# A change to a kernel

A Trainium2 kernel in Tile for eight cores. Each change is traced through the code before it is run; then its result is given, and at the end why.

## The inputs

From the reference program:

~~~python
kernel_name = 'mk_prb_d1_jaxref_r4_5be171'
~~~

The reference program's inputs, by name, type and shape, before any split over the cores:

~~~text
L0_attn_x: bfloat16 [8, 512, 256]
L0_attn_WQ: bfloat16 [256, 256]
L0_attn_WK: bfloat16 [256, 256]
L0_attn_WV: bfloat16 [256, 256]
L0_attn_WO: bfloat16 [256, 256]
L0_ffn_Wq: bfloat16 [16, 256, 64]
L0_ffn_Wk: bfloat16 [16, 256, 64]
L0_ffn_Wv: bfloat16 [16, 8, 256, 64]
L0_ffn_Wo: bfloat16 [16, 8, 64, 256]
L0_ffn_Wsel_v: bfloat16 [16, 8, 256]
L0_ffn_Wsel_o: bfloat16 [16, 8, 256]
L0_ffn_ln1_g: bfloat16 [256]
L0_ffn_ln1_b: bfloat16 [256]
L0_ffn_ln2_g: bfloat16 [256]
L0_ffn_ln2_b: bfloat16 [256]
L0_ffn_W1: bfloat16 [256, 1024]
L0_ffn_b1: bfloat16 [1024]
L0_ffn_W2: bfloat16 [1024, 256]
L0_ffn_b2: bfloat16 [256]
~~~

## The kernel

This version passes the check below. Lines that stand in the diff are not repeated here, as marked.

~~~python
import numpy as np
import concourse.bass as bass
import concourse.tile as tile
from concourse import mybir
from concourse.masks import make_identity
FP32 = mybir.dt.float32
BF16 = mybir.dt.bfloat16
ACT = mybir.ActivationFunctionType
ALU = mybir.AluOpType
AX = mybir.AxisListType
SHIFT = 16.0
def input_shard_spec():
    return {"L0_attn_x": (("core_a", "core_b", "hbm"), None, None)}
def _rope_tables():
    half = 16
    inv = 10000.0 ** (-np.arange(half, dtype=np.float64) / half)
    ang = np.arange(512, dtype=np.float64)[None, :] * inv[:, None]
    cos = np.tile(np.cos(ang), (8, 1)).astype(np.float32)
    sin = np.tile(np.sin(ang), (8, 1)).astype(np.float32)
    return cos, sin
def kernel(tc, ins, outs):
    nc = tc.nc
    out = outs[0]
    x_d = ins["L0_attn_x"]
    cos_np, sin_np = _rope_tables()
    cos_d = nc.inline_tensor(cos_np, name="rope_cos")
    sin_d = nc.inline_tensor(sin_np, name="rope_sin")
    from contextlib import ExitStack
    with ExitStack() as es:
        def sb(name, bufs=1):
            return es.enter_context(tc.sbuf_pool(name=name, bufs=bufs))
# ... lines 32 to 43 stand in the diff
        early_es = ExitStack()
        early = early_es.enter_context(tc.sbuf_pool(name="early", bufs=1))
        early2 = early_es.enter_context(tc.sbuf_pool(name="early2", bufs=2))
        psA = es.enter_context(tc.psum_pool(name="psA", bufs=1))
        ps2 = es.enter_context(tc.psum_pool(name="ps2", bufs=2))
        def ld(out_, in_):
            return nc.sync.dma_start(out=out_, in_=in_)
        ident = const.tile([128, 128], BF16, name="ident")
        make_identity(nc, ident[:])
        ones = const.tile([128, 64], BF16, name="ones")
        nc.gpsimd.memset(ones[:], 1.0)
        tie = const.tile([128, 32, 8], FP32, name="tie")
        for e in range(8):
            nc.gpsimd.memset(tie[:, :, e], -1e-6 * e)
        epsb = const.tile([128, 1], FP32, name="epsb")
        nc.gpsimd.memset(epsb[:], 1e-5)
        shb = const.tile([128, 1], FP32, name="shb")
        nc.gpsimd.memset(shb[:], -SHIFT)
        nc.scalar.preload_act_table_set("natural_log_exp_and_others")
        xs = act.tile([128, 4, 256], BF16, name="xs")
        ld(xs[:], x_d[0].rearrange("(t p) d -> p t d", p=128))
        wsel = wts.tile([128, 2, 256], BF16, name="wsel")
        ld(wsel[:, 0, :], ins["L0_ffn_Wsel_v"].rearrange("h e d -> (h e) d"))
        ld(wsel[:, 1, :], ins["L0_ffn_Wsel_o"].rearrange("h e d -> (h e) d"))
        wk = early.tile([128, 16, 2, 64], BF16, name="wk")
        wq = early.tile([128, 16, 2, 64], BF16, name="wq")
        for w_, n_ in ((wq, "L0_ffn_Wq"), (wk, "L0_ffn_Wk")):
            ld(w_[:].rearrange("a h j p -> a h (j p)"),
               ins[n_].rearrange("h (a j) p -> a h (j p)", j=2))
        wqr = early.tile([128, 2, 4, 256], BF16, name="wqr")
        wkr = early.tile([128, 2, 4, 256], BF16, name="wkr")
        for eng, wr, w_ in ((nc.vector, wkr, wk), (nc.gpsimd, wqr, wq)):
            for part in range(2):
                eng.tensor_copy(wr[:, :, part, :].rearrange("a j (h i) -> a j h i", h=16),
                                w_[:, :, :, 16 * part:16 * part + 16].rearrange("a h j i -> a j h i"))
            eng.tensor_copy(wr[:, :, 2:4, :].rearrange("a j c m -> a j (c m)").rearrange("a j (h i) -> a j h i", h=16),
                            w_[:, :, :, 32:64].rearrange("a h j i -> a j h i"))
        cos = const.tile([128, 512], BF16, name="cos")
        sin = const.tile([128, 512], BF16, name="sin")
        nc.gpsimd.dma_start(out=cos[:], in_=cos_d[:])
        nc.gpsimd.dma_start(out=sin[:], in_=sin_d[:])
        wv_t = {}
        def load_wv(h):
            t = wvp.tile([128, 8, 128], BF16, name="wv")
            ld(t[:], ins["L0_ffn_Wv"][h].rearrange("e (a j) p -> a e (j p)", j=2))
            wv_t[h] = t
        load_wv(0)
        load_wv(1)
        w1q = wts.tile([128, 2, 256], BF16, name="w1q")
        w1k = wts.tile([128, 2, 256], BF16, name="w1k")
        w1v = wts.tile([128, 2, 256], BF16, name="w1v")
        for w_, n_ in ((w1q, "L0_attn_WQ"), (w1k, "L0_attn_WK"), (w1v, "L0_attn_WV")):
            ld(w_[:], ins[n_].rearrange("(a j) c -> a j c", j=2))
        w1o = wts.tile([128, 4, 256], BF16, name="w1o")
        nc.gpsimd.memset(w1o[:], 0.0)
        wo_src = ins["L0_attn_WO"].rearrange("(g i r) c -> i r g c", g=4, i=4, r=16)
        for i in range(4):
            ld(w1o[32 * i:32 * i + 16, :, :], wo_src[i])
        w1qp = wts.tile([128, 2, 16, 32], BF16, name="w1qp")
        w1kp = wts.tile([128, 2, 16, 32], BF16, name="w1kp")
# ... lines 104 to 109 stand in the diff
            mv = small.tile([128, 2], FP32, name="bmv")
            nc.vector.bn_aggr(out=mv[:], in_=st[:])
            lg = small.tile([128, 1], FP32, name="blg")
            nc.scalar.activation(out=lg[:], in_=mv[:, 1:2], func=ACT.Ln, bias=epsb[:])
            rs = small.tile([128, 1], FP32, name="brs")
            nc.scalar.activation(out=rs[:], in_=lg[:], func=ACT.Exp, scale=-0.5)
            return mv, rs
        xn = act.tile([128, 4, 256], FP32, name="xn")
        xT = act.tile([128, 2, 512], BF16, name="xT")
        xTl = act.tile([128, 2, 512], BF16, name="xTl")
        wselT = wts.tile([128, 2, 256], BF16, name="wselT")
        pw = ps2.tile([128, 2, 256], BF16, name="Y")
        for g in range(2):
            for j in range(2):
                nc.tensor.transpose(pw[:, j, 128 * g:128 * g + 128], wsel[:, g, j::2], ident[:])
        nc.vector.tensor_copy(wselT[:], pw[:])
        for t in range(4):
            mv, rs = ln_stats(xs[:, t, :])
            nc.vector.tensor_scalar(out=xn[:, t, :], in0=xs[:, t, :], scalar1=mv[:, 0:1], scalar2=rs[:],
                                    op0=ALU.subtract, op1=ALU.mult)
            xhi = work.tile([128, 256], BF16, name="xhi")
            xlo = work.tile([128, 256], BF16, name="xlo")
            nc.vector.tensor_copy(xhi[:], xn[:, t, :])
            nc.vector.tensor_sub(xlo[:], xn[:, t, :], xhi[:])
            pt = ps2.tile([128, 2, 2, 128], BF16, name="S")
            for k, src in ((0, xhi), (1, xlo)):
                for j in range(2):
                    nc.tensor.transpose(pt[:, k, j, :], src[:, j::2], ident[:])
            nc.vector.tensor_copy(xT[:, :, 128 * t:128 * t + 128], pt[:, 0])
# ... lines 139 to 144 stand in the diff
            ts = slice(128 * t, 128 * t + 128)
            n = 0
            for src in (xT, xTl):
                for j in range(2):
# ... lines 149 to 193 stand in the diff
                t2 = early2.tile([128, 512], BF16, name="t2")
                ra = early2.tile([128, 512], BF16, name="ra")
                rb = early2.tile([128, 512], BF16, name="rb")
                nc.vector.tensor_mul(t1[:], A[:], cos[:])
                nc.vector.tensor_mul(t2[:], B[:], sin[:])
                nc.vector.tensor_sub(ra[:], t1[:], t2[:])
                t3 = early2.tile([128, 512], BF16, name="t1")
                t4 = early2.tile([128, 512], BF16, name="t2")
                nc.vector.tensor_mul(t3[:], A[:], sin[:])
                nc.vector.tensor_mul(t4[:], B[:], cos[:])
# ... lines 204 to 283 stand in the diff
                ld(wo[64 * hh:64 * hh + 64], ins["L0_ffn_Wo"][2 * c + hh].rearrange("e p d -> p e d"))
            gbs = []
            for eh in range(2):
                gb = gbp.tile([128, 4, 512], BF16, name="gb")
                for hh in range(2):
                    h = 2 * c + hh
                    ld(gb[64 * hh:64 * hh + 64].rearrange("p e s -> p (e s)"),
# ... lines 291 to 426 stand in the diff
            inc = cc.remote_dma_broadcast_einops(every[:], yo[:].rearrange("p t d -> p (t d)"), remote_sem=recv,
                                                 repeat="R p f -> S p R f")
            cc.wait_inc(recv, inc, acquire=[every[:]])
        ev = every[:].rearrange("p r (t d) -> p r t d", t=4)
        for r in range(8):
            ld(out[r].rearrange("(t p) d -> p t d", p=128), ev[:, r])
~~~

## The check

Each version is built for the chip and then run in the instruction-level simulator with its race detector on. The run must end, and the outputs must be finite and agree with the reference within bounds. A version can fail by a data race, a semaphore race, a deadlock, NaN or inf, wrong values, a read of memory that it has not written, or a refusal by the build. The simulator fills memory that was never written with NaN and refuses most reads of bytes that still belong to an earlier tile. Tile gives a tile its slot at its first write; tiles of one tag take their slots in the order in which the code first writes them, while other ready work may be reordered; a deadlock over slots is found when the kernel is built.

## Change 1, to the kernel above

~~~diff
--- before.py
+++ after.py
@@ -32,12 +32,12 @@
         const = sb("const")
         wts = sb("wts")
         act = sb("act")
-        wvp = sb("wvp", 3)
+        wvp = sb("wvp", 5)
         wop = sb("wop", 2)
         gbp = sb("gbp", 3)
         work = sb("work", 2)
         ypool = sb("ypool", 2)
-        vpool = sb("vpool", 2)
+        vpool = sb("vpool", 3)
         ppool = sb("ppool", 2)
         small = sb("small", 4)
         dram = es.enter_context(tc.tile_pool(name="dram", bufs=1, space=bass.MemoryType.DRAM))
@@ -104,6 +104,9 @@
         for wp, w_ in ((w1qp, w1q), (w1kp, w1k)):
             nc.gpsimd.memset(wp[:], 0.0)
             nc.gpsimd.tensor_copy(wp[:, :, :, 0:16], w_[:].rearrange("a j (h r) -> a j h r", h=16))
+        man = tc.manual_schedule(engines={mybir.EngineType.PE, mybir.EngineType.Activation, mybir.EngineType.DVE,
+                                          mybir.EngineType.Pool})
+        man.__enter__()
         def ln_stats(src_ap):
             st = small.tile([128, 6], FP32, name="bst")
             nc.vector.bn_stats(out=st[:], in_=src_ap)
@@ -139,6 +142,33 @@
             nc.scalar.copy(xTl[:, :, 128 * t:128 * t + 128], pt[:, 1])
         gv = act.tile([128, 4, 128], FP32, name="gv")
         go = act.tile([128, 4, 128], BF16, name="go")
+        logit_o = act.tile([128, 4, 16, 8], FP32, name="logit_o")
+        def gate(t, g, dst, pl):
+            if g == 0:
+                l = early2.tile([128, 16, 8], FP32, name="gl")
+                nc.vector.tensor_add(l[:], pl[:, 0], tie[:, 0:16, :])
+                nc.vector.tensor_add(logit_o[:, t], pl[:, 1], tie[:, 0:16, :])
+                l = l[:]
+            else:
+                l = logit_o[:, t]
+            m1 = small.tile([128, 16, 1], FP32, name="gm1")
+            nc.vector.reduce_max(m1[:], l, axis=AX.X)
+            k1 = early2.tile([128, 16, 8], FP32, name="gk1")
+            nc.vector.tensor_tensor(k1[:], l, m1[:].to_broadcast([128, 16, 8]), op=ALU.is_ge)
+            l2 = early2.tile([128, 16, 8], FP32, name="gl2")
+            nc.vector.scalar_tensor_tensor(l2[:], k1[:], -1e30, l, op0=ALU.mult, op1=ALU.add)
+            m2 = small.tile([128, 16, 1], FP32, name="gm2")
+            nc.vector.reduce_max(m2[:], l2[:], axis=AX.X)
+            k2 = early2.tile([128, 16, 8], FP32, name="gk2")
+            nc.vector.tensor_tensor(k2[:], l, m2[:].to_broadcast([128, 16, 8]), op=ALU.is_ge)
+            ex = early2.tile([128, 128], FP32, name="gex")
+            nc.scalar.activation(out=ex[:], in_=l.rearrange("p h e -> p (h e)"), func=ACT.Exp, scale=-1.0)
+            nc.gpsimd.tensor_scalar(out=ex[:], in0=ex[:], scalar1=1e18, scalar2=None, op0=ALU.min)
+            l1p = early2.tile([128, 128], FP32, name="gl1p")
+            nc.scalar.activation(out=l1p[:], in_=ex[:], func=ACT.Ln, bias=1.0)
+            sg = early2.tile([128, 128], FP32, name="gsg")
+            nc.scalar.activation(out=sg[:], in_=l1p[:], func=ACT.Exp, scale=-1.0)
+            nc.vector.tensor_mul(dst[:, t, :], sg[:], k2[:].rearrange("p h e -> p (h e)"))
         lg_ps = []
         for t in range(4):
             pl = ps2.tile([128, 2, 16, 8], FP32, name="S")
@@ -149,45 +179,37 @@
                     nc.tensor.matmul(pl[:].rearrange("p a h e -> p (a h e)"), src[:, j, ts], wselT[:, j, :],
                                      start=(n == 0), stop=(n == 3))
                     n += 1
-            for g, dst in ((0, gv), (1, go)):
-                l = early2.tile([128, 16, 8], FP32, name="gl")
-                nc.vector.tensor_add(l[:], pl[:, g], tie[:, 0:16, :])
-                m1 = small.tile([128, 16, 1], FP32, name="gm1")
-                nc.vector.reduce_max(m1[:], l[:], axis=AX.X)
-                k1 = early2.tile([128, 16, 8], FP32, name="gk1")
-                nc.vector.tensor_tensor(k1[:], l[:], m1[:].to_broadcast([128, 16, 8]), op=ALU.is_ge)
-                l2 = early2.tile([128, 16, 8], FP32, name="gl2")
-                nc.vector.scalar_tensor_tensor(l2[:], k1[:], -1e30, l[:], op0=ALU.mult, op1=ALU.add)
-                m2 = small.tile([128, 16, 1], FP32, name="gm2")
-                nc.vector.reduce_max(m2[:], l2[:], axis=AX.X)
-                k2 = early2.tile([128, 16, 8], FP32, name="gk2")
-                nc.vector.tensor_tensor(k2[:], l[:], m2[:].to_broadcast([128, 16, 8]), op=ALU.is_ge)
-                ex = early2.tile([128, 128], FP32, name="gex")
-                nc.scalar.activation(out=ex[:], in_=l[:].rearrange("p h e -> p (h e)"), func=ACT.Exp, scale=-1.0)
-                nc.gpsimd.tensor_scalar(out=ex[:], in0=ex[:], scalar1=1e18, scalar2=None, op0=ALU.min)
-                l1p = early2.tile([128, 128], FP32, name="gl1p")
-                nc.scalar.activation(out=l1p[:], in_=ex[:], func=ACT.Ln, bias=1.0)
-                sg = early2.tile([128, 128], FP32, name="gsg")
-                nc.scalar.activation(out=sg[:], in_=l1p[:], func=ACT.Exp, scale=-1.0)
-                nc.vector.tensor_mul(dst[:, t, :], sg[:], k2[:].rearrange("p h e -> p (h e)"))
+            lg_ps.append(pl)
+            gate(t, 0, gv, pl)
         goT = act.tile([128, 512], BF16, name="goT")
-        pg = ps2.tile([128, 512], BF16, name="S")
-        for t in range(4):
-            nc.tensor.transpose(pg[:, 128 * t:128 * t + 128], go[:, t, :], ident[:])
-        nc.scalar.copy(goT[:], pg[:])
         goT_d = dram.tile([128, 512], BF16, name="goT_d")
-        ld(goT_d[:], goT[:])
+        def emit_go():
+            for t in range(4):
+                gate(t, 1, go, None)
+            pg = ps2.tile([128, 512], BF16, name="S")
+            for t in range(4):
+                nc.tensor.transpose(pg[:, 128 * t:128 * t + 128], go[:, t, :], ident[:])
+            nc.scalar.copy(goT[:], pg[:])
+            ld(goT_d[:], goT[:])
         qk_d = [dram.tile([16, 64, 512], BF16, name=f"qk_d{i}") for i in range(2)]
-        for qi, w_ in ((1, wkr), (0, wqr)):
+        kT = act.tile([128, 8, 512], BF16, name="kT")
+        qT = act.tile([128, 8, 512], BF16, name="qT")
+        flip = [0]
+        def proj_bank():
+            flip[0] ^= 1
+            return ps2.tile([128, 512], FP32, name="Y") if flip[0] else psA.tile([128, 512], FP32, name="PV" if flip[0] else "SM")
+        def proj(lhs, rhs, dst):
+            pp = proj_bank()
+            for j in range(2):
+                nc.tensor.matmul(pp[:], lhs(j), rhs(j), start=(j == 0), stop=(j == 1))
+            nc.scalar.copy(dst, pp[:])
+        for qi, w_, dstT in ((1, wkr, kT), (0, wqr, qT)):
+            dv = qk_d[qi][:].rearrange("(c h) p s -> (h p) c s", h=2)
             for a in range(2):
                 ab = []
                 for part in range(2):
-                    pp = ps2.tile([128, 512], FP32, name="Y")
-                    for j in range(2):
-                        nc.tensor.matmul(pp[:], w_[:, j, part, 128 * a:128 * a + 128], xT[:, j, :],
-                                         start=(j == 0), stop=(j == 1))
                     e = early2.tile([128, 512], BF16, name=f"ro{part}")
-                    nc.scalar.copy(e[:], pp[:])
+                    proj(lambda j: w_[:, j, part, 128 * a:128 * a + 128], lambda j: xT[:, j, :], e[:])
                     ab.append(e)
                 A, B = ab
                 t1 = early2.tile([128, 512], BF16, name="t1")
@@ -204,80 +226,104 @@
                 nc.vector.tensor_add(rb[:], t3[:], t4[:])
                 ld(qk_d[qi][8 * a:8 * a + 8, 0:16, :], ra[:])
                 ld(qk_d[qi][8 * a:8 * a + 8, 16:32, :], rb[:])
-            for a in range(4):
-                pp = ps2.tile([128, 512], FP32, name="Y")
-                for j in range(2):
-                    nc.tensor.matmul(pp[:], w_[:, j, 2 + a // 2, 128 * (a % 2):128 * (a % 2) + 128], xT[:, j, :],
-                                     start=(j == 0), stop=(j == 1))
-                e = early2.tile([128, 512], BF16, name="pas")
-                nc.scalar.copy(e[:], pp[:])
-                ld(qk_d[qi][4 * a:4 * a + 4, 32:64, :], e[:])
-        kT = act.tile([128, 8, 512], BF16, name="kT")
-        qT = act.tile([128, 8, 512], BF16, name="qT")
-        ld(kT[:], qk_d[1][:].rearrange("(c h) p s -> (h p) c s", h=2))
-        ld(qT[:], qk_d[0][:].rearrange("(c h) p s -> (h p) c s", h=2))
+                for a2 in (2 * a, 2 * a + 1):
+                    e = early2.tile([128, 512], BF16, name="pas")
+                    proj(lambda j: w_[:, j, 2 + a2 // 2, 128 * (a2 % 2):128 * (a2 % 2) + 128], lambda j: xT[:, j, :], e[:])
+                    ld(qk_d[qi][4 * a2:4 * a2 + 4, 32:64, :], e[:])
+                ld(dstT[:, 4 * a:4 * a + 4, :], dv[:, 4 * a:4 * a + 4, :])
+        QT1 = act.tile([128, 4, 512], BF16, name="QT1")
+        KT1 = act.tile([128, 4, 512], BF16, name="KT1")
+        V1 = act.tile([128, 4, 16, 32], BF16, name="V1")
+        o1T = act.tile([128, 4, 512], BF16, name="o1T")
+        nc.gpsimd.memset(V1[:], 0.0)
+        for g in range(4):
+            for dst, wp in ((KT1, w1kp), (QT1, w1qp)):
+                proj(lambda j: wp[:, j, 4 * g:4 * g + 4, :], lambda j: xT[:, j, :], dst[:, g, :])
+        for t in range(4):
+            pp = proj_bank()
+            for j in range(2):
+                nc.tensor.matmul(pp[:, 0:256], xT[:, j, 128 * t:128 * t + 128], w1v[:, j, :],
+                                 start=(j == 0), stop=(j == 1))
+            nc.scalar.copy(V1[:, t, :, 0:16], pp[:, 0:256].rearrange("p (h r) -> p h r", h=16))
+        emit_go()
         early_es.close()
         late = es.enter_context(tc.sbuf_pool(name="late", bufs=1, reuse_waits="tile"))
         ogpool = es.enter_context(tc.sbuf_pool(name="ogpool", bufs=3, reuse_waits="tile"))
-        accs = [psA.tile([128, 2, 256], FP32, name=f"acc{i}") for i in range(2)]
         def softmax_norm(pv, sm, dst):
             L = work.tile([128, 512], FP32, name="L")
             nc.scalar.activation(out=L[:], in_=sm[:], func=ACT.Ln)
             nc.scalar.activation(out=L[:], in_=L[:], func=ACT.Exp, scale=-1.0)
             nc.vector.tensor_mul(dst, pv[:], L[:])
-        def v_stage(c):
-            vt = vpool.tile([128, 4, 2, 64], BF16, name="vt")
-            for t in range(4):
-                ts = slice(128 * t, 128 * t + 128)
-                yg = ypool.tile([128, 2, 512], BF16, name="yg")
-                for hh in range(2):
-                    h = 2 * c + hh
-                    y = ps2.tile([128, 512], FP32, name="Y")
-                    for j in range(2):
-                        nc.tensor.matmul(y[:], xT[:, j, ts], wv_t[h][:, :, 64 * j:64 * j + 64],
-                                         start=(j == 0), stop=(j == 1))
-                    nc.vector.tensor_tensor(
-                        yg[:, hh, :].rearrange("p (e q) -> p e q", e=8), y[:].rearrange("p (e q) -> p e q", e=8),
-                        gv[:, t, 8 * h:8 * h + 8].unsqueeze(2).to_broadcast([128, 8, 64]), op=ALU.mult)
-                a1 = ypool.tile([128, 2, 256], BF16, name="a1")
-                nc.vector.tensor_add(a1[:], yg[:, :, 0:256], yg[:, :, 256:512])
-                a2 = ypool.tile([128, 2, 128], BF16, name="a2")
-                nc.vector.tensor_add(a2[:], a1[:, :, 0:128], a1[:, :, 128:256])
-                nc.vector.tensor_add(vt[:, t], a2[:, :, 0:64], a2[:, :, 64:128])
-            return vt
-        def attn_stage(c, vt):
-            P = ppool.tile([128, 2, 4, 512], BF16, name="P", tag="P")
-            for t in range(4):
-                for hh in range(2):
-                    s = ps2.tile([128, 512], FP32, name="S")
-                    nc.tensor.matmul(s[:], kT[64 * hh:64 * hh + 64, c, 128 * t:128 * t + 128],
-                                     qT[64 * hh:64 * hh + 64, c, :], start=True, stop=True)
-                    nc.scalar.activation(out=P[:, hh, t, :], in_=s[:], func=ACT.Exp, scale=0.125, bias=shb[:])
+        vts = {}
+        def v_unit(c, t):
+            if t == 0:
+                vts[c] = vpool.tile([128, 4, 2, 64], BF16, name="vt")
+            vt = vts[c]
+            ts = slice(128 * t, 128 * t + 128)
+            yg = ypool.tile([128, 2, 512], BF16, name="yg")
+            for hh in range(2):
+                h = 2 * c + hh
+                y = ps2.tile([128, 512], FP32, name="Y")
+                for j in range(2):
+                    nc.tensor.matmul(y[:], xT[:, j, ts], wv_t[h][:, :, 64 * j:64 * j + 64],
+                                     start=(j == 0), stop=(j == 1))
+                nc.vector.tensor_tensor(
+                    yg[:, hh, :].rearrange("p (e q) -> p e q", e=8), y[:].rearrange("p (e q) -> p e q", e=8),
+                    gv[:, t, 8 * h:8 * h + 8].unsqueeze(2).to_broadcast([128, 8, 64]), op=ALU.mult)
+            a1 = ypool.tile([128, 2, 256], BF16, name="a1")
+            nc.vector.tensor_add(a1[:], yg[:, :, 0:256], yg[:, :, 256:512])
+            a2 = ypool.tile([128, 2, 128], BF16, name="a2")
+            nc.vector.tensor_add(a2[:], a1[:, :, 0:128], a1[:, :, 128:256])
+            nc.vector.tensor_add(vt[:, t], a2[:, :, 0:64], a2[:, :, 64:128])
+        Ps = {}
+        def s_unit(c, t):
+            if t == 0:
+                Ps[c] = ppool.tile([128, 2, 4, 512], BF16, name="P", tag="P")
+            P = Ps[c]
+            ss = []
+            for hh in range(2):
+                s_ = ps2.tile([128, 512], FP32, name="S")
+                nc.tensor.matmul(s_[:], kT[64 * hh:64 * hh + 64, c, 128 * t:128 * t + 128],
+                                 qT[64 * hh:64 * hh + 64, c, :], start=True, stop=True)
+                ss.append(s_)
+            for hh in range(2):
+                nc.scalar.activation(out=P[:, hh, t, :], in_=ss[hh][:], func=ACT.Exp, scale=0.125, bias=shb[:])
+        oTs = {}
+        def pv_unit(c):
+            P, vt = Ps[c], vts[c]
             pv = psA.tile([128, 512], FP32, name="PV")
             sm = psA.tile([128, 512], FP32, name="SM")
             for t in range(4):
                 for hh in range(2):
-                    nc.tensor.matmul(pv[64 * hh:64 * hh + 64, :], vt[:, t, hh, :], P[:, hh, t, :],
+                    nc.tensor.matmul(sm[64 * hh:64 * hh + 64, :], ones[:], P[:, hh, t, :],
                                      start=(t == 0), stop=(t == 3))
             for t in range(4):
                 for hh in range(2):
-                    nc.tensor.matmul(sm[64 * hh:64 * hh + 64, :], ones[:], P[:, hh, t, :],
+                    nc.tensor.matmul(pv[64 * hh:64 * hh + 64, :], vt[:, t, hh, :], P[:, hh, t, :],
                                      start=(t == 0), stop=(t == 3))
             oT = work.tile([128, 512], BF16, name="oT")
             softmax_norm(pv, sm, oT[:])
-            return oT
-        def o_stage(c, oT, wo, gb):
-            for eh in range(2):
-                og = ogpool.tile([128, 4, 512], BF16, name="og")
+            oTs[c] = oT
+        ogs = {}
+        def og_unit(c, eh, es_):
+            if (c, eh) not in ogs:
+                ogs[c, eh] = ogpool.tile([128, 4, 512], BF16, name="og")
+            og = ogs[c, eh]
+            for e in es_:
+                eng = nc.gpsimd if e == 3 else nc.vector
+                eng.tensor_mul(og[:, e, :], oTs[c][:], wos[c][1][eh][:, e, :])
+        accs = []
+        def o_unit(c, eh, ts_=range(4)):
+            og, wo = ogs[c, eh], wos[c][0]
+            if not accs:
+                accs.extend(psA.tile([128, 2, 256], FP32, name=f"acc{i}") for i in range(2))
+            for t in ts_:
                 for e in range(4):
-                    eng = nc.gpsimd if e == 3 else nc.vector
-                    eng.tensor_mul(og[:, e, :], oT[:], gb[eh][:, e, :])
-                for t in range(4):
-                    for e in range(4):
-                        nc.tensor.matmul(accs[t // 2][:, t % 2, :], og[:, e, 128 * t:128 * t + 128],
-                                         wo[:, 4 * eh + e, :],
-                                         start=(c == 0 and eh == 0 and e == 0 and t % 2 == 0),
-                                         stop=(c == 7 and eh == 1 and e == 3), skip_group_check=True)
+                    nc.tensor.matmul(accs[t // 2][:, t % 2, :], og[:, e, 128 * t:128 * t + 128],
+                                     wo[:, 4 * eh + e, :],
+                                     start=(c == 0 and eh == 0 and e == 0 and t % 2 == 0),
+                                     stop=(c == 7 and eh == 1 and e == 3), skip_group_check=True)
+        wos = {}
         def load_wo(c):
             wo = wop.tile([128, 8, 256], BF16, name="wo")
             for hh in range(2):
@@ -291,136 +337,166 @@
                        goT_d[8 * h + 4 * eh:8 * h + 4 * eh + 4, :].rearrange("e s -> (e s)").unsqueeze(0)
                        .to_broadcast([64, 2048]))
                 gbs.append(gb)
-            return wo, gbs
-        QT1 = act.tile([128, 4, 512], BF16, name="QT1")
-        KT1 = act.tile([128, 4, 512], BF16, name="KT1")
-        V1 = act.tile([128, 4, 16, 32], BF16, name="V1")
-        o1T = act.tile([128, 4, 512], BF16, name="o1T")
-        nc.gpsimd.memset(V1[:], 0.0)
-        def mha_proj():
-            for dst, wp in ((QT1, w1qp), (KT1, w1kp)):
-                for g in range(4):
-                    pp = ps2.tile([128, 512], FP32, name="Y")
-                    for j in range(2):
-                        nc.tensor.matmul(pp[:], wp[:, j, 4 * g:4 * g + 4, :], xT[:, j, :],
-                                         start=(j == 0), stop=(j == 1))
-                    nc.scalar.copy(dst[:, g, :], pp[:])
-            for t in range(4):
-                pp = ps2.tile([128, 256], FP32, name="Y")
-                for j in range(2):
-                    nc.tensor.matmul(pp[:], xT[:, j, 128 * t:128 * t + 128], w1v[:, j, :],
-                                     start=(j == 0), stop=(j == 1))
-                nc.scalar.copy(V1[:, t, :, 0:16], pp[:].rearrange("p (h r) -> p h r", h=16))
-        def mha_group(g):
-            P1s = []
-            for t in range(4):
-                n0 = 128 * t
-                P1 = late.tile([128, 4, 512 - n0], BF16, name=f"P1{t}")
-                P1s.append(P1)
-                for i in range(4):
-                    s = ps2.tile([128, 512], FP32, name="S")
-                    nc.tensor.matmul(s[:, n0:], KT1[32 * i:32 * i + 32, g, n0:n0 + 128], QT1[32 * i:32 * i + 32, g, n0:],
-                                     start=True, stop=True)
-                    nc.scalar.activation(out=P1[:, i, :], in_=s[:, n0:], func=ACT.Exp, scale=0.25)
-                nc.gpsimd.affine_select(out=P1[:, :, 0:128], in_=P1[:, :, 0:128],
-                                        pattern=[[0, 4], [1, 128]], compare_op=ALU.is_ge, fill=0.0, base=0,
-                                        channel_multiplier=-1)
+            wos[c] = (wo, gbs)
+        P1s = {}
+        def mha_s(g, t):
+            n0 = 128 * t
+            P1 = late.tile([128, 4, 512 - n0], BF16, name=f"P1{t}")
+            P1s[g, t] = P1
+            ss = []
+            for i in range(4):
+                s_ = (ps2.tile([128, 512], FP32, name="S") if i < 2 else
+                      psA.tile([128, 512], FP32, name=f"acc{i - 2}"))
+                nc.tensor.matmul(s_[:, n0:], KT1[32 * i:32 * i + 32, g, n0:n0 + 128], QT1[32 * i:32 * i + 32, g, n0:],
+                                 start=True, stop=True)
+                ss.append(s_)
+            for i in range(4):
+                nc.scalar.activation(out=P1[:, i, :], in_=ss[i][:, n0:], func=ACT.Exp, scale=0.25)
+            nc.gpsimd.affine_select(out=P1[:, :, 0:128], in_=P1[:, :, 0:128],
+                                    pattern=[[0, 4], [1, 128]], compare_op=ALU.is_ge, fill=0.0, base=0,
+                                    channel_multiplier=-1)
+        def mha_pv(g):
             pv = psA.tile([128, 512], FP32, name="PV")
             sm = psA.tile([128, 512], FP32, name="SM")
             for t in range(4):
                 n0 = 128 * t
-                for i in range(4):
-                    nc.tensor.matmul(pv[32 * i:32 * i + 32, n0:], V1[:, t, 4 * g + i, :], P1s[t][:, i, :],
-                                     start=(t == 0), stop=(t == 3), skip_group_check=True, tile_position=(0, 32 * i))
-            for t in range(4):
-                n0 = 128 * t
-                for i in range(4):
-                    nc.tensor.matmul(sm[32 * i:32 * i + 32, n0:], ones[:, 0:32], P1s[t][:, i, :],
-                                     start=(t == 0), stop=(t == 3), skip_group_check=True, tile_position=(0, 32 * i))
+                for dst in (sm, pv):
+                    for i in range(4):
+                        lhs = ones[:, 0:32] if dst is sm else V1[:, t, 4 * g + i, :]
+                        nc.tensor.matmul(dst[32 * i:32 * i + 32, n0:], lhs, P1s[g, t][:, i, :],
+                                         start=(t == 0), stop=(t == 3), skip_group_check=True,
+                                         tile_position=(0, 32 * i))
             softmax_norm(pv, sm, o1T[:, g, :])
         resb = act.tile([128, 4, 256], FP32, name="resb")
         lnb = {}
-        def mha_out():
+        for n_ in ("ln1_g", "ln1_b", "ln2_g", "ln2_b", "b2"):
+            lnb[n_] = const.tile([128, 256], BF16, name=f"bc_{n_}")
+        brow = const.tile([12, 128], BF16, name="brow")
+        bcol = const.tile([128, 12], FP32, name="bcol")
+        w1 = late.tile([128, 2, 1024], BF16, name="w1")
+        w2 = late.tile([128, 8, 256], BF16, name="w2")
+        def load_late():
+            for n_, tb in lnb.items():
+                ld(tb[:], ins["L0_ffn_" + n_][:].unsqueeze(0).to_broadcast([128, 256]))
+            ld(w1[:], ins["L0_ffn_W1"].rearrange("(a j) f -> a j f", j=2))
+            ld(w2[:], ins["L0_ffn_W2"].rearrange("(k a) d -> a k d", a=128))
+            ld(brow[0:8, :], ins["L0_ffn_b1"].rearrange("(k a) -> k a", a=128))
+            for n_, r0 in (("ln1_g", 8), ("ln1_b", 10)):
+                src = ins["L0_ffn_" + n_].rearrange("(a j) -> j a", j=2)
+                for j in range(2):
+                    with nc.allow_non_contiguous_dma("tiny"):
+                        ld(brow[r0 + j:r0 + j + 1, :], src[j:j + 1, :])
+        def mha_out(t):
+            pp = ps2.tile([128, 512], FP32, name="Y")
+            for g in range(4):
+                nc.tensor.matmul(pp[:, 0:256], o1T[:, g, 128 * t:128 * t + 128], w1o[:, g, :],
+                                 start=(g == 0), stop=(g == 3))
+            nc.vector.tensor_add(resb[:, t, :], pp[:, 0:256], xs[:, t, :])
+            nc.gpsimd.tensor_add(resb[:, t, :], resb[:, t, :], lnb["ln2_b"][:])
+        load_wv(2)
+        load_wv(3)
+        load_wo(0)
+        ms = [(g, t) for g in range(4) for t in range(4)]
+        vs = [(c, t) for c in range(2) for t in range(4)]
+        for n, (g, t) in enumerate(ms):
+            mha_s(g, t)
+            if t == 1 and g > 0:
+                mha_pv(g - 1)
+            if n % 2 == 1 or True:
+                k = n // 2
+                if n % 2 == 0:
+                    v_unit(*vs[k])
+            if n == 9:
+                load_wv(4)
+                load_wv(5)
+        for t in range(4):
+            s_unit(0, t)
+            if t == 1:
+                mha_pv(3)
+        load_late()
+        load_wo(1)
+        for c in range(8):
+            if c < 6 and c > 0:
+                load_wv(2 * c + 4)
+                load_wv(2 * c + 5)
+            if 0 < c < 7:
+                load_wo(c + 1)
+            pv_unit(c)
             for t in range(4):
-                pp = ps2.tile([128, 256], FP32, name="Y")
-                for g in range(4):
-                    nc.tensor.matmul(pp[:], o1T[:, g, 128 * t:128 * t + 128], w1o[:, g, :],
-                                     start=(g == 0), stop=(g == 3))
-                nc.vector.tensor_add(resb[:, t, :], pp[:], xs[:, t, :])
-                nc.gpsimd.tensor_add(resb[:, t, :], resb[:, t, :], lnb["ln2_b"][:])
-        vts = {0: v_stage(0)}
-        wos = {0: load_wo(0)}
-        for c in range(8):
-            if c < 7:
-                load_wv(2 * c + 2)
-                load_wv(2 * c + 3)
-                wos[c + 1] = load_wo(c + 1)
-            oT = attn_stage(c, vts[c])
-            if c < 7:
-                vts[c + 1] = v_stage(c + 1)
-            o_stage(c, oT, *wos[c])
-            if c == 0:
-                mha_proj()
-            if c in (1, 2, 3, 4):
-                mha_group(c - 1)
-            if c == 5:
-                for n_ in ("ln1_g", "ln1_b", "ln2_g", "ln2_b", "b2"):
-                    tb = const.tile([128, 256], BF16, name=f"bc_{n_}")
-                    ld(tb[:], ins["L0_ffn_" + n_][:].unsqueeze(0).to_broadcast([128, 256]))
-                    lnb[n_] = tb
-                w1 = late.tile([128, 2, 1024], BF16, name="w1")
-                ld(w1[:], ins["L0_ffn_W1"].rearrange("(a j) f -> a j f", j=2))
-                w2 = late.tile([128, 8, 256], BF16, name="w2")
-                ld(w2[:], ins["L0_ffn_W2"].rearrange("(k a) d -> a k d", a=128))
-                brow = const.tile([12, 128], BF16, name="brow")
-                ld(brow[0:8, :], ins["L0_ffn_b1"].rearrange("(k a) -> k a", a=128))
-                for n_, r0 in (("ln1_g", 8), ("ln1_b", 10)):
-                    src = ins["L0_ffn_" + n_].rearrange("(a j) -> j a", j=2)
-                    for j in range(2):
-                        with nc.allow_non_contiguous_dma("tiny"):
-                            ld(brow[r0 + j:r0 + j + 1, :], src[j:j + 1, :])
-                mha_out()
+                if c < 6:
+                    v_unit(c + 2, t)
+                if c < 7:
+                    s_unit(c + 1, t)
+                if c == 7:
+                    if t < 2:
+                        og_unit(c, t, (3, 0, 1, 2))
+                else:
+                    og_unit(c, t // 2, (3, 0) if t % 2 == 0 else (1, 2))
+                    if t % 2 == 1:
+                        o_unit(c, t // 2)
+                if c == 1:
+                    mha_out(t)
         pb = ps2.tile([128, 12], BF16, name="S")
         nc.tensor.transpose(pb[:], brow[:], ident[0:12, 0:12])
-        bcol = const.tile([128, 12], FP32, name="bcol")
         nc.vector.tensor_copy(bcol[:], pb[:])
         srcb = act.tile([128, 4, 256], FP32, name="srcb")
         zT = act.tile([128, 2, 512], BF16, name="zT")
-        for t in range(4):
+        hT = ppool.tile([128, 8, 512], BF16, name="hT", tag="P")
+        yo = act.tile([128, 4, 256], BF16, name="yo")
+        def ln1_unit(t):
             u = work.tile([128, 256], FP32, name="u")
             nc.vector.tensor_add(u[:], accs[t // 2][:, t % 2, :], xn[:, t, :])
             mv, rs = ln_stats(u[:])
             z = work.tile([128, 256], FP32, name="z")
-            nc.vector.tensor_scalar(out=z[:], in0=u[:], scalar1=mv[:, 0:1], scalar2=rs[:],
+            zb = work.tile([128, 256], BF16, name="zb")
+            nc.vector.tensor_scalar(out=zb[:], in0=u[:], scalar1=mv[:, 0:1], scalar2=rs[:],
                                     op0=ALU.subtract, op1=ALU.mult)
-            zb = work.tile([128, 256], BF16, name="zb")
-            nc.scalar.copy(zb[:], z[:])
             pt = ps2.tile([128, 2, 128], BF16, name="S")
             for j in range(2):
                 nc.tensor.transpose(pt[:, j, :], zb[:, j::2], ident[:])
             for j in range(2):
                 nc.scalar.activation(out=zT[:, j, 128 * t:128 * t + 128], in_=pt[:, j, :], func=ACT.Identity,
                                      scale=bcol[:, 8 + j:9 + j], bias=bcol[:, 10 + j:11 + j])
+            nc.gpsimd.tensor_scalar(out=z[:], in0=u[:], scalar1=mv[:, 0:1], scalar2=rs[:],
+                                    op0=ALU.subtract, op1=ALU.mult)
             nc.gpsimd.tensor_mul(z[:], z[:], lnb["ln1_g"][:])
             nc.gpsimd.tensor_add(z[:], z[:], lnb["ln1_b"][:])
             nc.gpsimd.tensor_add(srcb[:, t, :], z[:], lnb["b2"][:])
-        hT = ppool.tile([128, 8, 512], BF16, name="hT", tag="P")
-        for k in range(8):
+        def w1_unit(k, half):
             pp = ps2.tile([128, 512], FP32, name="Y")
+            hs = slice(256 * half, 256 * half + 256)
             for j in range(2):
-                nc.tensor.matmul(pp[:], w1[:, j, 128 * k:128 * k + 128], zT[:, j, :], start=(j == 0), stop=(j == 1))
-            nc.scalar.activation(out=hT[:, k, :], in_=pp[:], func=ACT.Relu, bias=bcol[:, k:k + 1])
-        yo = act.tile([128, 4, 256], BF16, name="yo")
-        for t in range(4):
-            pp = ps2.tile([128, 256], FP32, name="S")
+                nc.tensor.matmul(pp[:, 0:256], w1[:, j, 128 * k:128 * k + 128], zT[:, j, hs],
+                                 start=(j == 0), stop=(j == 1))
+            if k % 2 == 0:
+                nc.scalar.activation(out=hT[:, k, hs], in_=pp[:, 0:256], func=ACT.Relu, bias=bcol[:, k:k + 1])
+            else:
+                nc.vector.tensor_scalar(out=hT[:, k, hs], in0=pp[:, 0:256], scalar1=bcol[:, k:k + 1], scalar2=0.0,
+                                        op0=ALU.add, op1=ALU.max)
+        def w2_unit(t):
+            pp = ps2.tile([128, 512], FP32, name="S")
             for k in range(8):
-                nc.tensor.matmul(pp[:], hT[:, k, 128 * t:128 * t + 128], w2[:, k, :], start=(k == 0), stop=(k == 7))
+                nc.tensor.matmul(pp[:, 0:256], hT[:, k, 128 * t:128 * t + 128], w2[:, k, :],
+                                 start=(k == 0), stop=(k == 7))
             u = work.tile([128, 256], FP32, name="u")
-            nc.vector.tensor_add(u[:], pp[:], srcb[:, t, :])
+            nc.vector.tensor_add(u[:], pp[:, 0:256], srcb[:, t, :])
             mv, rs = ln_stats(u[:])
             w = work.tile([128, 256], FP32, name="z")
             nc.vector.scalar_tensor_tensor(w[:], u[:], mv[:, 0:1], lnb["ln2_g"][:], op0=ALU.subtract, op1=ALU.mult)
             nc.vector.scalar_tensor_tensor(yo[:, t, :], w[:], rs[:], resb[:, t, :], op0=ALU.mult, op1=ALU.add)
+        o_unit(7, 0)
+        for t in range(4):
+            o_unit(7, 1, [t])
+        for t in range(4):
+            ln1_unit(t)
+        for half in range(2):
+            for k in range(8):
+                w1_unit(k, half)
+            if half == 0:
+                pass
+            for t in (2 * half, 2 * half + 1):
+                w2_unit(t)
+        man.__exit__(None, None, None)
         every = act.tile([128, 8, 1024], BF16, name="every")
         with tc.collective(replica_groups=[list(range(8))], shared_outs=[every[:]], sems=1) as cc:
             (recv,) = cc.sems
~~~

### Trace

1. The diff, hunk by hunk.
 - Pools: `wvp` goes 3 to 5, `vpool` 2 to 3.
 - `man = tc.manual_schedule(engines={PE, Activation, DVE, Pool})` opens before `ln_stats` and closes before the collective.
 - New `logit_o` and `gate`; the gate for `go` moves into `emit_go`.
 - `proj_bank` alternates `ps2` tag "Y" with `psA` tag "SM". The `kT`/`qT` loads are split by `a`.
 - The MHA projections move ahead of `early_es.close()`.
 - Stages become units: `v_unit`, `s_unit`, `pv_unit`, `og_unit`, `o_unit`. `accs` is now made lazily.
 - `mha_s` uses tags "S", "acc0", "acc1" in PSUM and P10 to P13 in `late`. `mha_pv` uses PV and SM.
 - New main loops; the tail is split into `ln1_unit`, `w1_unit`, `w2_unit`.

2. PSUM count. `psA` has PV, SM, acc0, acc1 at one buffer each: 4 banks. `ps2` has Y and S at two each: 4 banks. The total is 8, and the Trainium skill's PSUM page gives 8 banks of 2 KiB. Each `[128, 512]` FP32 tile fills one bank. In `proj_bank` the "PV" arm is unreachable, because that branch runs only when `flip[0]` is 0. It is harmless.

3. SBUF space, in KiB per partition. `act` 76 (with `logit_o` 2 and `every` 16), `const` about 6.2, `wts` 11, `wvp` 10, `wop` 8, `gbp` 12, `work` 13, `ypool` 7, `vpool` 3, `ppool` 16, `small` 1: roughly 163. The early pools add 16 and 21, giving about 200. The late pools add 18 and 12, giving about 193. The SBUF page states about 208 usable, so both phases fit with more than 5 KiB over.

4. Gates. `gate(t, 0, gv, pl)` writes `logit_o[:, t]` from `pl[:, 1]` before `pl` is let go, and `emit_go` reads it later. Every row t = 0..3 is written first. `nc.gpsimd.tensor_scalar` works on `ex`, which is in SBUF. Keeping `pl` in the `lg_ps` list adds no access, so the two S slots still rotate.

5. Do the `wv` slots cycle? Tiles 0 to 4 take five slots; wv5 needs wv0's. `v_unit(0, 3)` runs at n = 6 (k = 3), before `load_wv(5)` at n = 9. At c = 1, wv6 and wv7 need wv1 and wv2, last read at n = 6 and n = 14. At c = 5, wv14 and wv15 come before `v_unit(7, t)`. This closes.

6. Do `wo` and `gb` cycle? `load_wo(1)`'s second `gb` is the fourth tile in three slots and waits on `og_unit(0, 0)` at c = 0. That unit needs only `gb` (0, 0) and `oTs[0]`, whose loads were written earlier. `load_wo(2)` reuses wo0, read last in `o_unit(0, 1)` at c = 0. `vt` with three slots and `P` with two likewise follow their `pv_unit` readers. This closes.

7. The `P1` tiles: `late = ... sbuf_pool(name="late", bufs=1, ...)` and `P1 = late.tile([128, 4, 512 - n0], BF16, name=f"P1{t}")`. Each t has its own name and one slot. The old `mha_group` held four such tiles at once with `bufs=1`, so the names must be separate tags. Its PV and SM matmuls stood in the same group, before the next group wrote.

8. The new order of the loop `for n, (g, t) in enumerate(ms)`:
 - n = 0..3: `mha_s(0, 0..3)` fill P10 to P13. No `mha_pv` is written, because `if t == 1 and g > 0` fails for g = 0.
 - n = 4: `mha_s(1, 0)`, then `v_unit(0, 2)`.
 - n = 5: `mha_s(1, 1)`, then `mha_pv(0)`.
 Question: can `mha_s(1, 0)` write P10 before `mha_pv(0)` has read the old one?

9. At n = 4 PE writes four score tiles: S, S, acc0, acc1. Then ACT must run `nc.scalar.activation(out=P1[:, i, :], in_=ss[i][:, n0:], func=ACT.Exp, scale=0.25)`. It is the first write of the second P10 tile, so it needs the single P10 slot. The first P10 tile is still to be read by `P1s[g, t][:, i, :]` in `mha_pv(0)`, at t = 0 there. ACT therefore waits for `mha_pv(0)` on PE.

10. Can PE reach `mha_pv(0)`? Between them PE has the matmuls of `v_unit(0, 2)`, whose Y tiles are drained by DVE and proceed, and then those of `mha_s(1, 1)`. The first of these needs an S slot. Both S slots hold score tiles of `mha_s(1, 0)`, whose readers are the activations now waiting. acc0 and acc1 are held in the same way. So PE stops at the first matmul of `mha_s(1, 1)`, ahead of `mha_pv(0)`.

11. The cycle is: ACT `mha_s(1, 0)` waits for the P10 slot; that waits for PE `mha_pv(0)`; that stands behind PE `mha_s(1, 1)`; that waits for an S slot; that waits for the ACT activations of `mha_s(1, 0)`. Could the scheduler lift `mha_pv(0)` forward? Its data (P1 of g = 0, `V1`, PV, SM) would be ready, so free scheduling might. But PE and Activation are both named in `tc.manual_schedule(...)`, which by its name and arguments keeps those engines in written order. Its body is not printed; the finding rests on that reading.

12. Does anything else free P10? `reuse_waits="tile"` governs waits on reuse of pool space and adds no slot. `late` keeps `bufs=1`, and the change widens only `wvp` and `vpool`. Group 1 alone suffices; groups 2 and 3 repeat the pattern.

13. Remaining places. `accs` first takes acc0 and acc1 in `o_unit(0, 0)`, after every `mha_s`. `o_unit` starts once per bank, at t % 2 == 0 with e = 0, which fits the PSUM page's rule of one `first_mm` for groups sharing a bank. `hT` with tag "P" follows Ps[6]. `w2_unit` for t = 0, 1 reads only half 0 of `hT`. `lnb["ln2_b"]` is loaded by `load_late` before `mha_out` at c = 1. None fails.

14. The one fault is the slot cycle at n = 4 and 5: one buffer per `P1{t}`, with the readers of group g − 1 written after two score units of group g. With the written order held it occurs on every schedule, and a slot deadlock is found at the build, ahead of any run. The forecast is a deadlock.

Verdict before the run: it deadlocks (chance of passing: 5 in 100).

### Result

The version deadlocked.

~~~text
concourse.bass_interp.DeadlockException: Deadlock detected!
Tile wv_1011 (needed by I-1012, InstDMACopy from kernel.py::50) is waiting for a slot of tag 'wv' (without tag= or offset=, a tile's tag is its name) of pool 'wvp' (bufs=5); all of that tag's slots are held by wv_1009, wv_183, wv_185, wv_708, wv_710.
Tile wo_1414 (needed by I-1415, InstDMACopy from kernel.py::50) is waiting for a slot of tag 'wo' (without tag= or offset=, a tile's tag is its name) of pool 'wop' (bufs=2); all of that tag's slots are held by wo_1252, wo_712.
Tile P10_806 (needed by I-815, InstActivation from kernel.py::354) is waiting for a slot of tag 'P10' (without tag= or offset=, a tile's tag is its name) of pool 'late' (bufs=1); all of that tag's slots are held by P10_721.
Tile S_835 (needed by I-836, InstMatmult from kernel.py::350) is waiting for a slot of tag 'S' (without tag= or offset=, a tile's tag is its name) of pool 'ps2' (bufs=2); all of that tag's slots are held by S_807, S_809.
Tile gb_1258 (needed by I-1259, InstDMACopy from kernel.py::50) is waiting for a slot of tag 'gb' (without tag= or offset=, a tile's tag is its name) of pool 'gbp' (bufs=3); all of that tag's slots are held by gb_1255, gb_715, gb_718.
If the tiles on a line above must be live at the same time, raise bufs= for their tag or give some of them another tag.
Core 0, ins I-816, InstActivation from kernel.py::354 deadlocked waiting for instruction I-815, InstActivation from kernel.py::354 to start in instruction I-816
Core 0, ins I-817, InstActivation from kernel.py::354 deadlocked waiting for instruction I-816, InstActivation from kernel.py::354 to start in instruction I-817
Core 0, ins I-819, InstTensorScalarAffineSelect from kernel.py::355 deadlocked waiting for instruction I-816, InstActivation from kernel.py::354 to complete in instruction I-819
[cut]
~~~

## Trying a fix

Steps 9 to 11 found it: P10_806 (needed by I-815) waits for P10_721 in `late` (bufs=1), and S_835 (needed by I-836) for S_807 and S_809. A repair must write `mha_pv(g - 1)` before group g's first `mha_s`; that needs no more space.

~~~diff
--- before.py
+++ after.py
@@ -400,7 +400,7 @@
         vs = [(c, t) for c in range(2) for t in range(4)]
         for n, (g, t) in enumerate(ms):
+            if t == 0 and g > 0:
+                mha_pv(g - 1)
             mha_s(g, t)
-            if t == 1 and g > 0:
-                mha_pv(g - 1)
             if n % 2 == 1 or True:
                 k = n // 2
~~~

Every reader of a `P1` tile now stands before the next write under its name, for groups 1 to 3; group 3 is read inside the `s_unit(0, t)` loop, with no later `P1` write. Buffers and space stay as they were. The waiting `wv`, `wo` and `gb` tiles have their last readers before their dependents, so they should clear. The risk is a fault in the rewritten tail or in pool reuse that the build had not reached. Chance of passing: 83 in 100.

The patched version passed the check.

The run confirms that writing `mha_pv(g - 1)` ahead of group g's first scores cures the deadlock; the patched version was not run on a chip. The waiting wv, wo and gb tiles cleared with it. "A repair must write" is too strong: a second slot for the `P1` names is another place to mend, untested, about 10 KiB more. Given up are two score units written ahead of the previous group's PV and SM matmuls.

## Why change 1 failed

The rule, from the check's text, is that a tile gets its slot at its first write. That write therefore waits for the old tile's last reader, which must not stand behind work that the same write has to release. The stall further needs PE to keep written order under `tc.manual_schedule`.

Before the change, `mha_group` wrote its PV and SM matmuls inside the same group, before the next group wrote.

On a chip. The build stops while the instructions are being ordered, so no program exists and nothing reaches a chip.

The trace in hindsight. Steps 8 to 11 decided it, and they hold. Step 11 rested on a reading of `tc.manual_schedule`, whose body is not printed. The result supports that reading, since PE did not lift `mha_pv(0)` forward.

Steps 5 and 6 cleared wv, wo and gb. These appear in the message as waiting, but the patched version keeps their buffer counts and their loads and passes, so they were consequences of the one stall. The trace named no second fault, and the run showed none.

To carry over. When a change splits a stage into units under a manual schedule, find for each tag whose slots are all taken the last reader of the tile that must leave. Check that neither what this reader needs nor what stands before it on its engine waits for the new tile's first write. A reader written after that write is no fault by itself: the load of the fourth `gb` tile is written before `og_unit(0, 0)`, which reads the first, and the patched version passes.
